# A change to a kernel

A Trainium2 kernel in raw Bass. Each change is traced through the code before it is run; then its result is given, and at the end why.

## The inputs

From the reference program:

~~~python
kernel_name = 'mk_seq_postln_d1_jaxref_r8_7c2ab9'
~~~

The reference program's inputs, by name, type and shape:

~~~text
L0_attn_x: float32 [8, 256, 256]
L0_attn_Wq: float32 [256, 256]
L0_attn_Wk: float32 [64, 256]
L0_attn_Wv: float32 [64, 256]
L0_attn_Wo: float32 [256, 256]
L0_ffn_gate_w: float32 [32, 256]
L0_ffn_w11: float32 [32, 128, 256]
L0_ffn_w33: float32 [32, 128, 256]
L0_ffn_w22: float32 [32, 256, 128]
L0_ffn_sw1: float32 [256, 256]
L0_ffn_sw2: float32 [256, 256]
L0_ffn_sw3: float32 [256, 256]
~~~

## The kernel

This version passes the check below. Parts that the changes do not touch are left out, as marked.

~~~python
from contextlib import ExitStack
import concourse.bass as bass
from concourse import mybir
F32 = mybir.dt.float32
F32R = mybir.dt.float32r
BF16 = mybir.dt.bfloat16
I32 = mybir.dt.int32
U32 = mybir.dt.uint32
ALU = mybir.AluOpType
ACT = mybir.ActivationFunctionType
AX = mybir.AxisListType
P = 128
BATCH, SEQ, DIM = 8, 256, 256
TOKENS = BATCH * SEQ
TILES = TOKENS // P
KC = DIM // P
HEADS, GROUPS, HD = 16, 4, 16
# ... lines 18 to 20 left out
EXPERTS, INTER = 32, 128
RGROUPS, TOPG, TOPK = 8, 4, 6
ROUTE_SCALE = 2.5
EPS = 1e-5
ROW = DIM + 2
REGION = TOKENS + P
SLOTS = TOKENS * TOPK // P + EXPERTS
# ... lines 28 to 34 stand in the diff
UNROLL = 8
C_ID, C_TRI, C_IOTA, C_REG, C_SLOT, C_END = 0, 128, 256, 288, 320, 321
def need(eng, semaphore, value):
    if not isinstance(value, int) or value > 0:
        eng.wait_ge(semaphore, value)
def need_apart(eng, semaphore, value, passed):
# ... lines 41 to 46 stand in the diff
        def sb(name, shape, dt=F32, where=ctx):
# ... lines 48 to 53 stand in the diff
        k_scratch = dram("k_scratch", [GROUPS, 4, HD, SEQ])
        routed = dram("routed", [EXPERTS * REGION + P, ROW])
        expert_out = dram("expert_out", [TOKENS * TOPK, DIM])
        x_sum = sb("x_sum", [P, TILES, DIM])
        x1T_all = sb("x1T_all", [P, KC, TOKENS])
        cst = sb("cst", [P, C_END])
        ident = cst[:, C_ID:C_ID + P]
# ... lines 61 to 64 left out
        wo_sb = sb("wo_sb", [P, GROUPS, DIM])
        gw_sb = sb("gw_sb", [P, KC, P])
        sw1_sb = sb("sw1_sb", [P, KC, DIM])
        sw3_sb = sb("sw3_sb", [P, KC, DIM])
        sw2_sb = sb("sw2_sb", [P, KC, DIM])
        attn_T = [sb(f"attn_T{i}", [P, GROUPS, SEQ]) for i in range(2)]
        resid = sb("resid", [P, 2, DIM])
        x1 = [sb(f"x1_{i}", [P, 2, DIM]) for i in range(2)]
        x1T = [sb(f"x1T_{i}", [P, KC, SEQ]) for i in range(2)]
        rows = sb("rows", [P, 2, TOPK, ROW])
        codes = sb("codes", [P, TILES, TOPK], I32)
        empty = sb("empty", [P, ROW])
        bn = sb("bn", [P, 2, 6])
        mv = sb("mv", [P, 2, 2])
        small = sb("small", [P, 8, 2])
# ... lines 80 to 105 left out
        before = sb("before", [P, EXPERTS])
# ... lines 107 to 109 left out
        slot_tab = sb("slot_tab", [1, 2, P], I32)
# ... lines 111 to 129 left out
        early.close()
        late = ctx
        out_t = out.rearrange("b s d -> (b s) d").rearrange("(t p) d -> t p d", p=P)
        w13_sb = sb("w13_sb", [P, EXPERTS, KC, 2 * INTER], F32, late)
        w2_sb = sb("w2_sb", [P, EXPERTS, DIM], F32, late)
# ... lines 135 to 148 stand in the diff
        late_loaded = sem("late_loaded")
        xt_loaded = [sem(f"xt_loaded{i}") for i in range(2)]
        xn_loaded = [sem(f"xn_loaded{i}") for i in range(2)]
        set_up = sem("set_up")
        pool_set_up = sem("pool_set_up")
        dve_passed, pool_passed, sp_passed = sem("dve_passed"), sem("pool_passed"), sem("sp_passed")
        q_projected, q_hi_ready, q_lo_ready = sem("q_projected"), sem("q_hi_ready"), sem("q_lo_ready")
        kv_projected, k_hi_ready, k_lo_ready = sem("kv_projected"), sem("k_hi_ready"), sem("k_lo_ready")
        v_copied = sem("v_copied")
        qk_stored = sem("qk_stored")
        qk_packed = [sem(f"qk_packed{i}") for i in range(2)]
        scores_ready, biased, probs_ready = sem("scores_ready"), sem("biased"), sem("probs_ready")
        pt_ready, pt_copied, pv_done = sem("pt_ready"), sem("pt_copied"), sem("pv_done")
        l_inv_ready, normed, wo_done = sem("l_inv_ready"), sem("normed"), sem("wo_done")
        ln_step, ln_root, x1_ready = sem("ln_step"), sem("ln_root"), sem("x1_ready")
        x1t_ready, x1t_copied, x1t_kept = sem("x1t_ready"), sem("x1t_copied"), sem("x1t_kept")
        logits_ready, gate_exp, gate_step, ranks_ready = (
            sem("logits_ready"), sem("gate_exp"), sem("gate_step"), sem("ranks_ready"))
        picks, first_copied = sem("picks"), sem("first_copied")
        rows_copied, scattered = sem("rows_copied"), sem("scattered")
        counts_ready, fin_step, slots_turned, tails_written = (
# ... lines 170 to 182 stand in the diff
            body(0, 0, 0, post=False, nxt=True)
            with eng.Fori(0, (BATCH - 2) // 2) as i:
                body(2 * i + 1, 1, i, post=True, nxt=True)
# ... lines 186 to 198 stand in the diff
            sp.dma_start(wk_sb[:], wk).then_inc(w_loaded, 16)
            sp.dma_start(wv_sb[:], wv).then_inc(w_loaded, 16)
            def load_xt(b, par):
                need(sp, kv_projected, b - 1)
                sp.dma_start(xt[par][:], xT[:, bass.ds(b * SEQ, SEQ)].rearrange("(c p) t -> p c t", p=P)
                             ).then_inc(xt_loaded[par], 16)
            def load_xn(b, par):
                need(sp, ln_step, LN_STEPS * (b - 2) + 1)
                sp.dma_start(xn[par][:], x[bass.ds(b * SEQ, SEQ), :].rearrange("(t p) d -> p t d", p=P)
                             ).then_inc(xn_loaded[par], 16)
            def pack(b, par, h):
                need_apart(sp, qk_packed[1 - par], 96 * (h + par), sp_passed)
# ... lines 211 to 224 left out
                src = q_scratch.rearrange("(i a) c d t -> a (c d) i t", a=2)
                for a in range(2):
                    for c1 in range(2):
                        r = 64 * a + 32 * c1
                        sp.dma_start(q_pack[par][r:r + 32].bitcast(F32), src[a]).then_inc(qk_packed[par], 16)
# ... lines 230 to 238 left out
            sp.dma_start(bias_sb[:], bias).then_inc(w_loaded, 16)
# ... lines 240 to 246 left out
            def keep_x1t(b, par):
                sp.wait_ge(x1t_copied, b + 1)
                sp.dma_start(x1T_all[:, :, bass.ds(b * SEQ, SEQ)], x1T[par][:]).then_inc(x1t_kept, 16)
            def body(b, par, h, post, nxt):
                if nxt:
                    if post:
                        load_xt(b + 1, 1 - par)
                    pack(b + 1, 1 - par, h + par)
                if post:
                    keep_x1t(b - 1, 1 - par)
                    if nxt:
                        load_xn(b + 1, 1 - par)
            attention_loop(sp, body)
            sp.wait_ge(ln_step, LN_STEPS * (BATCH - 1) + 1)
            sp.wait_ge(pv_done, 4 * BATCH)
            for c in range(4):
                e = slice(8 * c, 8 * c + 8)
                sp.dma_start(w13_sb[:, e], w13[:, e]).then_inc(late_loaded, 16)
            sp.dma_start(w2_sb[:], w2).then_inc(late_loaded, 16)
# ... lines 266 to 268 left out
            with sp.Fori(0, EXPERTS) as e:
                at = sp.value_load(tail_at[0:1, bass.ds(e, 1)], min_val=0, max_val=EXPERTS * REGION)
                sp.dma_start(routed[bass.ds(at, P), :], empty[:]).then_inc(tails_written, 16)
            sp.dma_start(routed[EXPERTS * REGION:EXPERTS * REGION + P, :], empty[:]).then_inc(tails_written, 16)
            sp.wait_ge(tails_written, 16 * (EXPERTS + 1))
            sp.wait_ge(scattered, 16 * 2 * TOPK * BATCH)
            sp.wait_ge(fin_step, 15)
# ... lines 276 to 311 stand in the diff
            def project_q(b, par, h):
                pe.wait_ge(xt_loaded[par], 16 * (h + 1))
                need(pe, q_lo_ready, b)
                need(pe, x1t_copied, b - 2)
                for m in range(2):
                    for c in range(KC):
                        last = pe.matmul(Q_BANK[:, SEQ * m:SEQ * m + SEQ], wq_sb[:, c, P * m:P * m + P],
                                         xt[par][:, c, :], start=(c == 0), stop=(c == KC - 1))
                last.then_inc(q_projected, 1)
            def project_kv(b, par):
                need(pe, picks, 2 * (b - 2))
                for c in range(KC):
                    pe.matmul(KV_BANK[0:GROUPS * HD, 0:SEQ], wk_sb[:, c, :], xt[par][:, c, :],
                              start=(c == 0), stop=(c == KC - 1))
                for t in range(2):
                    for c in range(KC):
                        last = pe.matmul(KV_BANK[:, SEQ + P * t:SEQ + P * t + P], xt[par][:, c, P * t:P * t + P],
                                         wv_sb[:, c, :], start=(c == 0), stop=(c == KC - 1))
                last.then_inc(kv_projected, 1)
# ... lines 331 to 339 left out
            def turn_probs(b, g, j):
# ... lines 341 to 345 left out
                if j < 2:
                    for r in (2 * j, 2 * j + 1):
                        for qb in range(2):
                            at = SEQ * (r % 2) + P * qb
                            last = pe.transpose(pb[:, at:at + P], probs[g % 2][qb][:, r, 0:P], ident)
                else:
                    for r in range(REP):
                        last = pe.transpose(pb[:, P * r:P * r + P], probs[g % 2][1][:, r, P:2 * P], ident)
                last.then_inc(pt_ready, 1)
            def values(b, par, g):
# ... lines 356 to 359 left out
                for bank_, lhs in ((O_BANK, v_sb[par]), (L_BANK, None)):
                    for kb, pT in ((0, pT0[g % 2]), (1, pT1[g % 2])):
                        for r in range(REP):
                            w = ones32[:] if lhs is None else lhs[:, kb, 32 * g:32 * g + 32]
                            last = pe.matmul(bank_[32 * r:32 * r + 32, P * kb:SEQ], w, pT[:, r, :],
                                             start=(kb == 0), stop=(kb == 1), skip_group_check=True)
                last.then_inc(pv_done, 1)
            def project_out(b, par):
                pe.wait_ge(normed, 4 * b + 4)
                pe.wait_ge(k_lo_ready, min(b + 3, BATCH) if isinstance(b, int) else b + 3)
                pe.wait_ge(v_copied, min(b + 3, BATCH) if isinstance(b, int) else b + 3)
                for t in range(2):
                    for g in range(GROUPS):
                        last = pe.matmul(KV_BANK[:, DIM * t:DIM * t + DIM], attn_T[par][:, g, P * t:P * t + P],
                                         wo_sb[:, g, :], start=(g == 0), stop=(g == GROUPS - 1))
                last.then_inc(wo_done, 1)
            def turn_x1(b, par):
                pe.wait_ge(x1_ready, 2 * b + 2)
                pe.wait_ge(q_lo_ready, min(b + 3, BATCH) if isinstance(b, int) else b + 3)
                for c in range(KC):
                    for t in range(2):
                        last = pe.transpose(Q_BANK[:, SEQ * c + P * t:SEQ * c + P * t + P],
                                            x1[par][:, t, P * c:P * c + P], ident)
                last.then_inc(x1t_ready, 1)
            def gate(b, par):
                pe.wait_ge(x1t_copied, b + 1)
                pe.wait_ge(ln_step, LN_STEPS * b + 1)
                for t in range(2):
                    for c in range(KC):
                        last = pe.matmul(KV_BANK[:, P * t:P * t + P], x1T[par][:, c, P * t:P * t + P],
                                         gw_sb[:, c, :], start=(c == 0), stop=(c == KC - 1))
                last.then_inc(logits_ready, 1)
            def ranks(b, par):
                pe.wait_ge(gate_step, GATE_STEPS * b + 22)
                for t in range(2):
                    at = KV_BANK[:, SEQ + EXPERTS * t:SEQ + EXPERTS * t + EXPERTS]
                    pe.matmul(at, tri[:], chosen[:, t, :], start=True, stop=False)
                    last = pe.matmul(at, ones_b[:], seen[par][t][:], start=False, stop=True)
                last.then_inc(ranks_ready, 1)
            def body(b, par, h, post, nxt):
                o = 1 - par
                for g in range(GROUPS):
                    for u in range(4):
                        if g < GROUPS - 1:
                            scores(b, par, h, g + 1, u)
                        elif nxt:
                            scores(b + 1, o, h + par, 0, u)
                        if u < 3:
                            turn_probs(b, g, u)
                        if g == 2 and u == 1 and post:
                            turn_x1(b - 1, o)
                    if g == 0:
                        if post:
                            values(b - 1, o, GROUPS - 1)
                        if nxt:
                            project_q(b + 1, o, h + par)
                            project_kv(b + 1, o)
                    if g == 1 and post:
                        project_out(b - 1, o)
                    if g == 2 and post:
                        gate(b - 1, o)
                    if g == 3 and post:
                        ranks(b - 1, o)
                    if g > 0:
                        values(b, par, g - 1)
# ... lines 425 to 436 left out
            pe.matmul(KV_BANK[:, 0:EXPERTS], ones_b[:], seen[0][0][:], start=True, stop=True).then_inc(counts_ready, 1)
            def shared(tb):
                n = 512
                for m in range(2):
                    need(pe, sh_act, 2 * tb - 1 + m)
                    for w, bk in ((sw1_sb, S_BANK[m]), (sw3_sb, T_BANK[m])):
                        for c in range(KC):
                            last = pe.matmul(bk[:], w[:, c, P * m:P * m + P], x1T_all[:, c, bass.ds(n * tb, n)],
                                             start=(c == 0), stop=(c == KC - 1))
                    last.then_inc(sh_up, 1)
                pe.wait_ge(sh_act, 2 * tb + 2)
                for t in range(4):
                    need(pe, sh_added, 4 * tb + t - 1)
                    for m in range(2):
                        last = pe.matmul((O_BANK, L_BANK)[t % 2][:, 0:DIM], sh_a[m][:, P * t:P * t + P],
                                         sw2_sb[:, m, :], start=(m == 0), stop=(m == 1))
                    last.then_inc(sh_down, 1)
            pe.wait_ge(x1t_kept, 16 * BATCH)
            shared(0)
            with pe.Fori(1, TOKENS // 512) as tb:
                shared(tb)
            pe.wait_ge(fin_step, 14)
            for k in range(2):
                last = pe.transpose(KV_BANK[0:1, P * k:P * k + P], fin[:, 6 + k:7 + k], ident)
            last.then_inc(slots_turned, 1)
# ... lines 462 to 506 stand in the diff
            def split_q(b):
                act.wait_ge(q_projected, b + 1)
                need(act, qk_stored, 128 * b)
                act.activation(q_hi[:].rearrange("p m t -> p (m t)"), Q_BANK[:], ACT.Copy, scale=QSCALE
                               ).then_inc(q_hi_ready, 1)
            def split_kv(b, par):
                act.wait_ge(kv_projected, b + 1)
                act.activation(k_hi[:], KV_BANK[0:GROUPS * HD, 0:SEQ], ACT.Copy).then_inc(k_hi_ready, 1)
                need(act, pv_done, 4 * (b - 1))
                act.activation(v_sb[par][:].rearrange("p t n -> p (t n)"), KV_BANK[:, SEQ:2 * SEQ], ACT.Copy
                               ).then_inc(v_copied, 1)
            def exps(b, g, u):
# ... lines 519 to 523 left out
                for r in range(2):
                    act.wait_ge(biased, 2 * unit + r + 1)
                    act.activation(probs[g % 2][qb][:, 2 * pair + r, :], s_neg[u][:, r, 0:n], ACT.Exp,
                                   bias=m_neg[:, u, r:r + 1], scale=-1.0).then_inc(probs_ready, 1)
# ... lines 528 to 537 left out
            def ln_first_root(b):
                act.wait_ge(ln_step, LN_STEPS * b + 6)
                act.activation(small[:, 1, :], small[:, 0, :], ACT.Ln).then_inc(ln_root, 1)
                act.wait_ge(ln_root, 2 * b + 1)
                act.activation(small[:, 2, :], small[:, 1, :], ACT.Exp, scale=-0.5).then_inc(ln_root, 1)
# ... lines 543 to 547 left out
            def gate_exps(b):
                act.wait_ge(logits_ready, b + 1)
                act.activation(e_neg[:], KV_BANK[:, 0:SEQ].rearrange("p (t e) -> p t e", e=P)[:, :, 0:EXPERTS],
                               ACT.Exp, scale=-1.0).then_inc(gate_exp, 1)
            def body(b, par, h, post, nxt):
                o = 1 - par
                for g in range(GROUPS):
                    if g == 2 and post:
                        ln_first_root(b - 1)
                    for u in range(4):
                        if g < GROUPS - 1:
                            exps(b, g + 1, u)
                        elif nxt:
                            exps(b + 1, 0, u)
                        if u < 3:
                            copy_pt(b, g, u)
                        if g == 2 and u == 1 and post:
                            copy_x1t(b - 1, o)
                    if g == 0 and nxt:
                        split_q(b + 1)
                        split_kv(b + 1, o)
                    if g == 2 and post:
                        gate_exps(b - 1)
# ... lines 571 to 574 left out
            attention_loop(act, body)
# ... lines 576 to 578 left out
            def shared(tb):
                for m in range(2):
                    act.wait_ge(sh_up, 2 * tb + m + 1)
                    need(act, sh_act, 2 * tb + m - 1)
                    act.activation(sh_g[m][:], S_BANK[m][:], ACT.Silu).then_inc(sh_silu, 1)
# ... lines 584 to 619 stand in the diff
            dve.memset(ones_b[:], 1.0).then_inc(set_up, 1)
            dve.memset(seen[0][0][:], 0.0).then_inc(set_up, 1)
            dve.memset(one_row[:], 1.0).then_inc(set_up, 1)
            for i in range(2):
                dve.memset(k_pack[i][P // 2:P, :, 0, :].bitcast(F32), 0.0).then_inc(set_up, 1)
# ... lines 625 to 627 left out
            def split_q(b):
                dve.wait_ge(q_hi_ready, b + 1)
                need(dve, qk_stored, 128 * b)
                dve.scalar_tensor_tensor(q_lo[:].rearrange("p m t -> p (m t)"), Q_BANK[:], QSCALE,
                                         q_hi[:].rearrange("p m t -> p (m t)").bitcast(F32),
                                         ALU.mult, ALU.subtract).then_inc(q_lo_ready, 1)
# ... lines 634 to 638 left out
            def bias_max(b, g, u):
# ... lines 640 to 644 left out
                for r in range(2):
                    dve.tensor_tensor_reduce(
                        out=s_neg[u][:, r, 0:n], in0=S_BANK[qb][:, n * r:n * r + n],
                        in1=bias_sb[:, REP * g + 2 * pair + r, SEQ - n:SEQ], scale=-1.0, scalar=BIG,
                        op0=ALU.add, op1=ALU.min, accum_out=m_neg[:, u, r:r + 1]).then_inc(biased, 1)
            def norm(b, par, g):
# ... lines 651 to 654 left out
                dve.reciprocal(l_inv[:], L_BANK[:, 0:SEQ]).then_inc(l_inv_ready, 1)
                dve.wait_ge(l_inv_ready, 4 * b + g + 1)
                dve.tensor_tensor(attn_T[par][:, g, :], O_BANK[:, 0:SEQ], l_inv[:], ALU.mult).then_inc(normed, 1)
            def ln_stats(b, par, h):
                n = LN_STEPS * b
# ... lines 660 to 662 left out
                dve.tensor_tensor(resid[:].rearrange("p t d -> p (t d)"), KV_BANK[:],
                                  xn[par][:].rearrange("p t d -> p (t d)"), ALU.add).then_inc(ln_step, 1)
                dve.wait_ge(ln_step, n + 1)
                for t in range(2):
                    dve.bn_stats(bn[:, t, :], resid[:, t, :]).then_inc(ln_step, 1)
                need_apart(dve, ln_step, n + 3, dve_passed)
                for t in range(2):
# ... lines 670 to 677 stand in the diff
                dve.wait_ge(semaphore, n + 2)
                dve.tensor_scalar(d, c, -0.5, 1.5, ALU.mult, ALU.add).then_inc(semaphore, 1)
                dve.wait_ge(semaphore, n + 3)
                dve.tensor_tensor(r, y, d, ALU.mult).then_inc(semaphore, 1)
# ... lines 682 to 688 stand in the diff
                    dve.tensor_scalar(x1[par][:, t, :], resid[:, t, :], mv[:, t, 0:1], small[:, 6, t:t + 1],
                                      ALU.subtract, ALU.mult).then_inc(x1_ready, 1)
            def router(b, par, part):
                n = GATE_STEPS * b
                done = [0]
# ... lines 694 to 696 left out
                def after(k):
                    need_apart(dve, gate_step, n + k, dve_passed)
                iota8 = iota[:, 0:RGROUPS]
                if part == 0:
                    dve.wait_ge(gate_exp, b + 1)
                    need(dve, gate_step, n)
                    op(1, dve.tensor_scalar(e_one[:], e_neg[:], 1.0, None, ALU.add))
# ... lines 704 to 768 left out
            def body(b, par, h, post, nxt):
                o = 1 - par
                for g in range(GROUPS):
                    if g == 2 and post:
                        ln_stats(b - 1, o, h - 1 + par)
                    for u in range(4):
                        if g < GROUPS - 1:
                            bias_max(b, g + 1, u)
                        elif nxt:
                            bias_max(b + 1, 0, u)
                        if g == 2 and u == 0 and post:
                            ln_apply(b - 1, o)
                        if g == 3 and u < 3 and post:
                            router(b - 1, o, u)
                    if g == 0:
                        if post:
                            norm(b - 1, o, GROUPS - 1)
                        if nxt:
                            split_q(b + 1)
                            split_k(b + 1)
                    if g > 0:
                        norm(b, par, g - 1)
                    if g == 3 and post:
                        router(b - 1, o, 3)
# ... lines 793 to 805 left out
            slot = cst[:, C_SLOT:C_SLOT + 1]
# ... lines 807 to 823 left out
            for k, f in enumerate(steps):
                need(dve, fin_step, k)
                f().then_inc(fin_step, 1)
            def shared(tb):
                for m in range(2):
                    dve.wait_ge(sh_silu, 2 * tb + m + 1)
                    need(dve, sh_down, 4 * tb)
                    dve.tensor_tensor(sh_a[m][:], T_BANK[m][:], sh_g[m][:], ALU.mult).then_inc(sh_act, 1)
                for t in range(4):
                    tile = x_sum[:, bass.ds(4 * tb + t, 1), :].rearrange("p a d -> p (a d)")
                    dve.wait_ge(sh_down, 4 * tb + t + 1)
                    dve.tensor_tensor(tile, (O_BANK, L_BANK)[t % 2][:, 0:DIM], tile, ALU.add).then_inc(sh_added, 1)
            dve.wait_ge(rows_copied, 4 * BATCH)
            shared(0)
            with dve.Fori(1, TOKENS // 512) as tb:
# ... lines 839 to 883 stand in the diff
            pool.memset(empty[:, DIM:DIM + 1].bitcast(I32), NO_ROW).then_inc(pool_set_up, 1)
            pool.memset(empty[:, DIM + 1:ROW], 0.0).then_inc(pool_set_up, 1)
            pool.iota(codes[:], [[P * TOPK, TILES], [1, TOPK]], base=0, channel_multiplier=TOPK
                      ).then_inc(pool_set_up, 1)
            def dispatch(b, par):
                need_apart(pool, x1_ready, 2 * b + 2, pool_passed)
                need_apart(pool, scattered, 16 * 2 * TOPK * b, pool_passed)
                pool.tensor_copy(x_sum[:, bass.ds(2 * b, 2), :], x1[par][:]).then_inc(rows_copied, 1)
                for t in range(2):
                    ins = pool.tensor_copy(rows[:, t, :, 0:DIM],
                                           x1[par][:, t, :].unsqueeze(1).to_broadcast([P, TOPK, DIM]))
# ... lines 895 to 898 left out
                pool.tensor_copy(rows[:, :, :, DIM:DIM + 1].bitcast(I32),
                                 codes[:, bass.ds(2 * b, 2), :].unsqueeze(3)).then_inc(rows_copied, 1)
                need_apart(pool, gate_step, GATE_STEPS * b + 18, pool_passed)
                pool.tensor_copy(rows[:, :, :, DIM + 1:ROW], weight[:].unsqueeze(3)).then_inc(rows_copied, 1)
                need_apart(pool, gate_step, GATE_STEPS * b + GATE_STEPS, pool_passed)
                need_apart(pool, rows_copied, 4 * b + 4, pool_passed)
                need_apart(pool, first_copied, b + 1, pool_passed)
                for t in range(2):
                    for j in range(TOPK):
                        pool.indirect_dma_start(
                            routed, bass.IndirectOffsetOnAxis(ap=position[:, t, j:j + 1], axis=0),
                            rows[:, t, j, :], None).then_inc(scattered, 16)
            pool.wait_ge(pool_set_up, 4)
            dispatch(0, 0)
            with pool.Fori(0, (BATCH - 2) // 2) as i:
# ... lines 914 to 928 stand in the diff
    c = np.zeros((P, C_END), np.float32)
    c[:, C_ID:C_ID + P] = np.eye(P)
    c[:, C_TRI:C_TRI + P] = np.triu(np.ones((P, P)), 1)
    c[:, C_IOTA:C_IOTA + EXPERTS] = np.arange(EXPERTS)
    c[:, C_REG:C_REG + EXPERTS] = np.arange(EXPERTS) * REGION
# ... lines 934 to 937 left out
    bias = -slopes[None, :, None] * root[:, None, :]
    return c, np.where(dist[:, None, :] >= 0, bias, np.float32(-1e30)).astype(np.float32)
def kernel(L0_attn_x, L0_attn_Wq, L0_attn_Wk, L0_attn_Wv, L0_attn_Wo, L0_ffn_gate_w,
# ... lines 941 to 954 left out
    consts, bias = _constants()
# ... lines 956 to 971 left out
~~~

## The check

Each version is built for the chip and then run in the instruction-level simulator with its race detector on. The run must end, and the outputs must be finite and agree with the reference within bounds. A version can fail by a data race, a semaphore race, a deadlock, NaN or inf, wrong values, a read of memory that it has not written, or a refusal by the build. The simulator fills memory that was never written with NaN and refuses most reads of bytes that still belong to an earlier tile.

## Change 1, to the kernel above

~~~diff
--- before.py
+++ after.py
@@ -28,7 +28,7 @@
 NO_ROW = 1 << 20
 LN_STEPS = 10
 GATE_STEPS = 24
-F_STEPS = 9
+F_STATS = 7
 W_LOADED = 16 * 10
 SET_UP = 9
 BIG = 3.0e38
@@ -41,6 +41,22 @@
     need(eng, semaphore, value)
     if not isinstance(value, int):
         eng.sem_inc(passed, 1)
+class Turn:
+    def __init__(self, eng, turn, slot=None):
+        keep = (lambda v: v) if isinstance(turn, int) else eng.snap
+        self.turn, self.slot = turn, slot
+        self.first = isinstance(turn, int) and turn == 0
+        self.counts = {-1: turn, 0: keep(turn + 1), 1: keep(turn + 2)}
+        self.counts16 = {d: keep(16 * self.counts[d]) for d in (-1, 0, 1)}
+    def exists(self, k, ahead):
+        at = self.slot if self.slot is not None else (k if self.first else UNROLL + k)
+        return 0 <= at + ahead < SLOTS
+    def wait(self, eng, semaphores, k, ahead, by=1, again=0):
+        at = k + ahead
+        d = at // UNROLL + again
+        if d < -1:
+            raise ValueError("not held in a register")
+        need(eng, semaphores[at % UNROLL], (self.counts16 if by == 16 else self.counts)[d])
 def build(nc, xT, x, wq, wk, wv, wo, bias, consts, gate_w, w13, w2, sw1, sw3, sw2, out):
     ctx, early = ExitStack(), ExitStack()
     with ctx:
@@ -48,6 +64,8 @@
             return where.enter_context(nc.sbuf_tensor(name, shape, dt))
         def sem(name):
             return ctx.enter_context(nc.semaphore(name))
+        def sems(name):
+            return [sem(f"{name}{k}") for k in range(UNROLL)]
         def dram(name, shape, dt=F32):
             return nc.dram_tensor(name, shape, dt, kind="Internal").ap()
         q_scratch = dram("q_scratch", [HEADS, 2, HD, SEQ])
@@ -135,14 +153,18 @@
         sh_g = [sb(f"sh_g{m}", [P, 512], F32, late) for m in range(2)]
         sh_a = [sb(f"sh_a{m}", [P, 512], F32, late) for m in range(2)]
         xg = [sb(f"xg{i}", [P, ROW], F32, late) for i in range(UNROLL)]
-        xgT = [sb(f"xgT{i}", [P, KC, P], F32, late) for i in range(2)]
-        eg = [sb(f"eg{i}", [P, INTER], F32, late) for i in range(2)]
+        xgT = [sb(f"xgT{i}", [P, KC, P], F32, late) for i in range(4)]
+        eg = [sb(f"eg{i}", [P, INTER], F32, late) for i in range(4)]
         ea = [sb(f"ea{i}", [P, INTER], F32, late) for i in range(2)]
         eaT = [sb(f"eaT{i}", [P, INTER], F32, late) for i in range(2)]
-        rows_y = [x1T_all[:, i, 0:TOPK * DIM] for i in range(2)]
-        y_sum = attn_T[1][:, 0, :]
-        f_out = [attn_T[0][:, i, :] for i in range(2)]
-        ey = [sb(f"ey{i}", [P, DIM], F32, late) for i in range(4)]
+        rows_y = [w13_sb[:, 3 * i:3 * i + 3].rearrange("p e c n -> p (e c n)") for i in range(4)]
+        f_out = w2_sb[:, 0:4].rearrange("p (k t) d -> p k t d", k=2)
+        f_resid = w2_sb[:, 4:6]
+        y_sum = w2_sb[:, 6, :]
+        f_bn = sb("f_bn", [P, 2, 2, 6])
+        f_mv = sb("f_mv", [P, 2, 2, 2])
+        f_small = sb("f_small", [P, 2, 8, 2])
+        ey = [rows[:, k // 4, k % 4, 0:DIM] for k in range(UNROLL)]
         bank = [ctx.enter_context(nc.psum_tensor(f"bank{i}", [P, 512], F32)) for i in range(8)]
         S_BANK, T_BANK, O_BANK, L_BANK, KV_BANK, Q_BANK = bank[0:2], bank[2:4], bank[4], bank[5], bank[6], bank[7]
         w_loaded = sem("w_loaded")
@@ -170,13 +192,13 @@
             sem("counts_ready"), sem("fin_step"), sem("slots_turned"), sem("tails_written"))
         sh_up, sh_silu, sh_act, sh_down, sh_added = (
             sem("sh_up"), sem("sh_silu"), sem("sh_act"), sem("sh_down"), sem("sh_added"))
-        xg_loaded = [sem(f"xg_loaded{i}") for i in range(UNROLL)]
-        xg_turned, xg_copied = sem("xg_turned"), sem("xg_copied")
-        gu_ready, e_silu, e_act = sem("gu_ready"), sem("e_silu"), sem("e_act")
-        ea_turned, ea_copied, e_down, ey_ready = sem("ea_turned"), sem("ea_copied"), sem("e_down"), sem("ey_ready")
-        ey_sent = [sem(f"ey_sent{i}") for i in range(4)]
-        yc_loaded = [sem(f"yc_loaded{i}") for i in range(2)]
-        f_step, f_root, f_done = sem("f_step"), sem("f_root"), sem("f_done")
+        xg_loaded, xg_turned, xg_copied = sems("xg_loaded"), sems("xg_turned"), sems("xg_copied")
+        gu_ready, e_silu, e_act = sems("gu_ready"), sems("e_silu"), sems("e_act")
+        ea_turned, ea_copied, e_down = sems("ea_turned"), sems("ea_copied"), sems("e_down")
+        ey_ready, ey_sent = sems("ey_ready"), sems("ey_sent")
+        y_loaded = [sem(f"y_loaded{i}") for i in range(4)]
+        f_summed, f_stat, f_root, f_fin, f_half, f_done = (
+            sem("f_summed"), sem("f_stat"), sem("f_root"), sem("f_fin"), sem("f_half"), sem("f_done"))
         out_stored = [sem(f"out_stored{i}") for i in range(2)]
         block = ctx.enter_context(nc.Block())
         def attention_loop(eng, body):
@@ -186,13 +208,20 @@
                 body(2 * i + 2, 0, i + 1, post=True, nxt=True)
             body(BATCH - 1, 1, (BATCH - 1) // 2, post=True, nxt=False)
         def slot_loop(eng, step):
-            for s in range(UNROLL):
-                step(s, s, 0)
+            for k in range(UNROLL):
+                step(k, Turn(eng, 0))
             with eng.Fori(1, SLOTS // UNROLL - 1) as i:
+                turn = Turn(eng, i)
                 for k in range(UNROLL):
-                    step(UNROLL * i + k, k, i)
+                    step(k, turn)
             for s in range(SLOTS - UNROLL, SLOTS + 2):
-                step(s, s % UNROLL, s // UNROLL)
+                step(s % UNROLL, Turn(eng, s // UNROLL, s))
+        def pair_loop(eng, body):
+            body(0, 0, 0)
+            with eng.Fori(0, (TILES // 2 - 2) // 2) as i:
+                body(2 * i + 1, 1, i)
+                body(2 * i + 2, 0, i + 1)
+            body(TILES // 2 - 1, 1, TILES // 4 - 1)
         @block.sync
         def _(sp):
             sp.dma_start(wq_sb[:], wq).then_inc(w_loaded, 16)
@@ -276,36 +305,45 @@
             def load_slot(s, k, turn):
                 at = sp.value_load(slot_tab[0:1, 0, bass.ds(s, 1)], min_val=0, max_val=EXPERTS * REGION)
                 if turn is not None:
-                    sp.wait_ge(ey_sent[k % 4], 16 * (turn * (UNROLL // 4) + k // 4 - 1))
+                    sp.wait_ge(ey_sent[k], turn)
                 sp.dma_start(xg[k][:], routed[bass.ds(at, P), :]).then_inc(xg_loaded[k], 16)
             sp.wait_ge(sh_added, 16)
             for k in range(UNROLL):
                 load_slot(k, k, None)
             with sp.Fori(1, SLOTS // UNROLL) as i:
+                sent = sp.snap(16 * i)
                 for k in range(UNROLL):
-                    load_slot(UNROLL * i + k, k, i)
-            for k in range(4):
-                sp.wait_ge(ey_sent[k], 16 * SLOTS // 4)
+                    load_slot(UNROLL * i + k, k, sent)
+            for k in range(UNROLL):
+                sp.wait_ge(ey_sent[k], 16 * SLOTS // UNROLL)
             y_view = expert_out.rearrange("(t p j) d -> t p (j d)", p=P, j=TOPK)
-            def load_y(t, k, again):
-                if again:
-                    sp.wait_ge(f_step, F_STEPS * (t - 2) + 1)
-                sp.dma_start(rows_y[k], y_view[bass.ds(t, 1)].rearrange("a p n -> (a p) n")
-                             ).then_inc(yc_loaded[k], 16)
-            def store(t, k):
-                sp.wait_ge(f_done, t + 1)
-                sp.dma_start(out_t[bass.ds(t, 1)].rearrange("a p d -> (a p) d"), f_out[k]
-                             ).then_inc(out_stored[k], 16)
+            def load_y(p, par, again=True):
+                for t in range(2):
+                    if again:
+                        if t == 0:
+                            sp.wait_ge(f_stat, F_STATS * (p - 2) + 1)
+                        else:
+                            sp.wait_ge(f_summed, p - 1)
+                    sp.dma_start(rows_y[2 * par + t], y_view[bass.ds(2 * p + t, 1)].rearrange("a p n -> (a p) n")
+                                 ).then_inc(y_loaded[2 * par + t], 16)
+            def store(p, par):
+                sp.wait_ge(f_half, p + 1)
+                sp.wait_ge(f_done, p + 1)
+                sp.dma_start(out_t[bass.ds(2 * p, 2)].rearrange("t p d -> p t d"), f_out[:, par]
+                             ).then_inc(out_stored[par], 16)
             load_y(0, 0, False)
             load_y(1, 1, False)
-            with sp.Fori(0, TILES // 2 - 1) as i:
-                for k in range(2):
-                    store(2 * i + k, k)
-                    load_y(2 * i + k + 2, k, True)
+            load_y(2, 0)
+            with sp.Fori(0, TILES // 4 - 2) as i:
+                load_y(2 * i + 3, 1)
+                store(2 * i, 0)
+                load_y(2 * i + 4, 0)
+                store(2 * i + 1, 1)
+            load_y(TILES // 2 - 1, 1)
+            for p in range(TILES // 2 - 4, TILES // 2):
+                store(p, p % 2)
             for k in range(2):
-                store(TILES - 2 + k, k)
-            for k in range(2):
-                sp.wait_ge(out_stored[k], 16 * TILES // 2)
+                sp.wait_ge(out_stored[k], 16 * TILES // 4)
         @block.tensor
         def _(pe):
             pe.wait_ge(w_loaded, W_LOADED)
@@ -462,45 +500,62 @@
             pe.wait_ge(fin_step, 15)
             pe.wait_ge(late_loaded, 16 * 5)
             pe.wait_ge(sh_added, TILES)
-            def turn_rows(s, k, turn):
-                pe.wait_ge(xg_loaded[k], 16 * (turn + 1))
-                need(pe, xg_copied, s - 1)
-                bk = (KV_BANK, Q_BANK)[k % 2]
+            def turn_rows(k, turn, ahead):
+                at = (k + ahead) % UNROLL
+                turn.wait(pe, xg_loaded, k, ahead, 16)
                 for c in range(KC):
-                    last = pe.transpose(bk[:, P * c:P * c + P], xg[k][:, P * c:P * c + P], ident)
-                last.then_inc(xg_turned, 1)
-            def gate_up(s, k):
-                e = pe.value_load(slot_tab[0:1, 1, bass.ds(s, 1)], min_val=0, max_val=EXPERTS - 1)
-                pe.wait_ge(xg_copied, s + 1)
-                need(pe, e_act, s - 1)
+                    last = pe.transpose((KV_BANK, Q_BANK)[at % 2][:, P * c:P * c + P],
+                                        xg[at][:, P * c:P * c + P], ident)
+                last.then_inc(xg_turned[at], 1)
+            def gate_up(k, turn, e):
+                turn.wait(pe, xg_copied, k, 0)
                 for c in range(KC):
-                    last = pe.matmul(S_BANK[k % 2][:, 0:2 * INTER], xgT[k % 2][:, c, :],
+                    last = pe.matmul(S_BANK[k % 2][:, 0:2 * INTER], xgT[k % 4][:, c, :],
                                      w13_sb[:, bass.ds(e, 1), c, :].rearrange("p a n -> p (a n)"),
                                      start=(c == 0), stop=(c == KC - 1))
-                last.then_inc(gu_ready, 1)
-                return e
-            def turn_act(s, k):
-                pe.wait_ge(e_act, s + 1)
-                need(pe, ea_copied, s - 1)
-                pe.transpose(T_BANK[k % 2][:, 0:P], ea[k % 2][:], ident).then_inc(ea_turned, 1)
-            def down(s, k, e=None):
-                e = pe.value_load(slot_tab[0:1, 1, bass.ds(s, 1)], min_val=0, max_val=EXPERTS - 1)
-                pe.wait_ge(ea_copied, s + 1)
-                need(pe, ey_ready, s - 1)
-                pe.matmul((O_BANK, L_BANK)[k % 2][:, 0:DIM], eaT[k % 2][:],
+                last.then_inc(gu_ready[k], 1)
+            def turn_act(k, turn):
+                at = (k - 1) % UNROLL
+                turn.wait(pe, e_act, k, -1)
+                pe.transpose(T_BANK[at % 2][:, 0:P], ea[at % 2][:], ident).then_inc(ea_turned[at], 1)
+            def down(k, turn, e):
+                at = (k - 2) % UNROLL
+                turn.wait(pe, ea_copied, k, -2)
+                pe.matmul((O_BANK, L_BANK)[at % 2][:, 0:DIM], eaT[at % 2][:],
                           w2_sb[:, bass.ds(e, 1), :].rearrange("p a n -> p (a n)"),
-                          start=True, stop=True).then_inc(e_down, 1)
-            def step(s, k, turn):
-                if not isinstance(s, int) or s < SLOTS:
-                    gate_up(s, k)
-                if not isinstance(s, int) or s + 1 < SLOTS:
-                    turn_rows(s + 1, (k + 1) % UNROLL, turn + (k + 1) // UNROLL)
-                if not isinstance(s, int) or s >= 2:
-                    down(s - 2, (k - 2) % UNROLL)
-                if not isinstance(s, int) or 1 <= s <= SLOTS:
-                    turn_act(s - 1, (k - 1) % UNROLL)
-            turn_rows(0, 0, 0)
+                          start=True, stop=True).then_inc(e_down[at], 1)
+            def expert_of(slot):
+                return pe.value_load(slot_tab[0:1, 1, bass.ds(slot, 1)], min_val=0, max_val=EXPERTS - 1)
+            experts = {}
+            def step(k, turn):
+                slot = UNROLL * turn.turn + k
+                if k == 0 and turn.exists(k, 0):
+                    experts.clear()
+                if turn.exists(k, 0):
+                    experts[k] = expert_of(slot)
+                    gate_up(k, turn, experts[k])
+                if turn.exists(k, 2):
+                    turn_rows(k, turn, 2)
+                if turn.exists(k, -2):
+                    if k < 2:
+                        e = expert_of(slot - 2)
+                    else:
+                        e = experts[k - 2]
+                    down(k, turn, e)
+                if turn.exists(k, -1):
+                    turn_act(k, turn)
+            for k in range(2):
+                turn_rows(k, Turn(pe, 0), 0)
             slot_loop(pe, step)
+            def final(p, par, h):
+                pe.wait_ge(y_loaded[2 * par + 1], 16 * (h + 1))
+                need(pe, f_done, p - 1)
+                tile = x_sum[:, bass.ds(2 * p + 1, 1), :].rearrange("p a d -> p (a d)")
+                for j in range(TOPK + 1):
+                    src = rows_y[2 * par + 1][:, DIM * j:DIM * j + DIM] if j < TOPK else tile
+                    last = pe.matmul(S_BANK[par][:, 0:DIM], ident, src, start=(j == 0), stop=(j == TOPK))
+                last.then_inc(f_summed, 1)
+            pair_loop(pe, final)
         @block.scalar
         def _(act):
             act.preload_act_table_set("natural_log_exp_and_others")
@@ -584,36 +639,48 @@
             shared(0)
             with act.Fori(1, TOKENS // 512) as tb:
                 shared(tb)
-            def step(s, k, turn):
-                loop = not isinstance(s, int)
-                if loop or s < SLOTS:
-                    act.wait_ge(gu_ready, s + 1)
-                    need(act, e_act, s - 1)
-                    act.activation(eg[k % 2][:], S_BANK[k % 2][:, 0:INTER], ACT.Silu).then_inc(e_silu, 1)
-                if loop or s + 1 < SLOTS:
-                    act.wait_ge(xg_turned, s + 2)
-                    need(act, gu_ready, s)
-                    act.activation(xgT[(k + 1) % 2][:].rearrange("p c t -> p (c t)"),
-                                   (KV_BANK, Q_BANK)[(k + 1) % 2][:, 0:DIM], ACT.Copy).then_inc(xg_copied, 1)
-                if loop or s >= 2:
-                    k2 = (k - 2) % UNROLL
-                    act.wait_ge(e_down, s - 1)
-                    turn2 = turn if k >= 2 else turn - 1
-                    need(act, ey_sent[k2 % 4], 16 * (2 * turn2 + k2 // 4))
-                    act.activation(ey[k2 % 4][:], (O_BANK, L_BANK)[k2 % 2][:, 0:DIM], ACT.Copy,
-                                   scale=xg[k2][:, DIM + 1:DIM + 2]).then_inc(ey_ready, 1)
-            act.wait_ge(xg_turned, 1)
-            act.activation(xgT[0][:].rearrange("p c t -> p (c t)"), KV_BANK[:, 0:DIM], ACT.Copy
-                           ).then_inc(xg_copied, 1)
+            def copy_rows(k, turn, ahead):
+                at = (k + ahead) % UNROLL
+                turn.wait(act, xg_turned, k, ahead)
+                act.activation(xgT[at % 4][:].rearrange("p c t -> p (c t)"),
+                               (KV_BANK, Q_BANK)[at % 2][:, 0:DIM], ACT.Copy).then_inc(xg_copied[at], 1)
+            def step(k, turn):
+                if k >= UNROLL - 2 and turn.exists(k, 0):
+                    turn.wait(act, ey_sent, k, 0, 16, again=-1)
+                if turn.exists(k, 0):
+                    turn.wait(act, gu_ready, k, 0)
+                    act.activation(eg[k % 4][:], S_BANK[k % 2][:, 0:INTER], ACT.Silu).then_inc(e_silu[k], 1)
+                if turn.exists(k, -2):
+                    at = (k - 2) % UNROLL
+                    turn.wait(act, e_down, k, -2)
+                    if k >= 2:
+                        turn.wait(act, ey_sent, k, -2, 16, again=-1)
+                    act.activation(ey[at], (O_BANK, L_BANK)[at % 2][:, 0:DIM], ACT.Copy,
+                                   scale=xg[at][:, DIM + 1:DIM + 2]).then_inc(ey_ready[at], 1)
+                if turn.exists(k, 2):
+                    copy_rows(k, turn, 2)
+            for k in range(2):
+                copy_rows(k, Turn(act, 0), 0)
             slot_loop(act, step)
-            def final_root(t):
-                act.wait_ge(f_step, F_STEPS * t + 5)
-                act.activation(small[:, 1, 0:1], small[:, 0, 0:1], ACT.Ln).then_inc(f_root, 1)
-                act.wait_ge(f_root, 2 * t + 1)
-                act.activation(small[:, 2, 0:1], small[:, 1, 0:1], ACT.Exp, scale=-0.5).then_inc(f_root, 1)
+            def final_apply(p, par, h):
+                act.wait_ge(f_fin, 5 * p + 5)
+                need(act, out_stored[par], 16 * h)
+                for t, src in enumerate((f_resid[:, par, :], S_BANK[par][:, 0:DIM])):
+                    last = act.activation(f_out[:, par, t, :], src, ACT.Identity, scale=f_small[:, par, 6, t:t + 1],
+                                          bias=f_small[:, par, 7, t:t + 1])
+                    if t == 0:
+                        last.then_inc(f_half, 1)
+                last.then_inc(f_done, 1)
+            def final(p, par, h):
+                act.wait_ge(f_stat, F_STATS * p + F_STATS)
+                act.activation(f_small[:, par, 1, :], f_small[:, par, 0, :], ACT.Ln).then_inc(f_root, 1)
+                act.wait_ge(f_root, 2 * p + 1)
+                act.activation(f_small[:, par, 2, :], f_small[:, par, 1, :], ACT.Exp, scale=-0.5).then_inc(f_root, 1)
+                if not isinstance(p, int) or p > 0:
+                    final_apply(p - 1, 1 - par, h - 1 + par)
             act.preload_act_table_set("natural_log_exp_and_others")
-            with act.Fori(0, TILES) as t:
-                final_root(t)
+            pair_loop(act, final)
+            final_apply(TILES // 2 - 1, 1, TILES // 4 - 1)
         @block.vector
         def _(dve):
             dve.memset(ones32[:], 1.0).then_inc(set_up, 1)
@@ -670,8 +737,8 @@
                     dve.bn_aggr(mv[:, t, :], bn[:, t, :]).then_inc(ln_step, 1)
                 dve.wait_ge(ln_step, n + 5)
                 dve.tensor_scalar(small[:, 0, :], mv[:, :, 1], EPS, None, ALU.add).then_inc(ln_step, 1)
-            def polish(semaphore, n, w):
-                v, y, a, c, d, r = (small[:, k, 0:w] for k in (0, 2, 3, 4, 5, 6))
+            def polish(semaphore, n, cols, w):
+                v, y, a, c, d, r = (cols[:, k, 0:w] for k in (0, 2, 3, 4, 5, 6))
                 dve.tensor_tensor(a, y, y, ALU.mult).then_inc(semaphore, 1)
                 dve.wait_ge(semaphore, n + 1)
                 dve.tensor_tensor(c, a, v, ALU.mult).then_inc(semaphore, 1)
@@ -682,7 +749,7 @@
                 dve.wait_ge(semaphore, n + 4)
             def ln_apply(b, par):
                 dve.wait_ge(ln_root, 2 * b + 2)
-                polish(ln_step, LN_STEPS * b + 6, 2)
+                polish(ln_step, LN_STEPS * b + 6, small, 2)
                 need(dve, x1t_ready, b)
                 need(dve, rows_copied, 4 * b)
                 for t in range(2):
@@ -839,45 +906,44 @@
                 shared(tb)
             dve.wait_ge(slots_turned, 1)
             dve.tensor_copy(slot_tab[0:1].rearrange("a k s -> a (k s)"), KV_BANK[0:1, 0:2 * P]).then_inc(fin_step, 1)
-            def step(s, k, turn):
-                loop = not isinstance(s, int)
-                if loop or s < SLOTS:
-                    dve.wait_ge(e_silu, s + 1)
-                    need(dve, ea_turned, s - 1)
-                    dve.tensor_tensor(ea[k % 2][:], S_BANK[k % 2][:, INTER:2 * INTER], eg[k % 2][:], ALU.mult
-                                      ).then_inc(e_act, 1)
-                if loop or 1 <= s <= SLOTS:
-                    k1 = (k - 1) % 2
-                    dve.wait_ge(ea_turned, s)
-                    need(dve, e_down, s - 2)
-                    dve.tensor_copy(eaT[k1][:], T_BANK[k1][:, 0:P]).then_inc(ea_copied, 1)
+            def step(k, turn):
+                if turn.exists(k, 0):
+                    turn.wait(dve, e_silu, k, 0)
+                    dve.tensor_tensor(ea[k % 2][:], S_BANK[k % 2][:, INTER:2 * INTER], eg[k % 4][:], ALU.mult
+                                      ).then_inc(e_act[k], 1)
+                if turn.exists(k, -1):
+                    at = (k - 1) % UNROLL
+                    turn.wait(dve, ea_turned, k, -1)
+                    dve.tensor_copy(eaT[at % 2][:], T_BANK[at % 2][:, 0:P]).then_inc(ea_copied[at], 1)
             slot_loop(dve, step)
-            def final(t, k, h):
-                n = F_STEPS * t
-                dve.wait_ge(yc_loaded[k], 16 * (h + 1))
-                need(dve, f_done, t)
-                need(dve, f_step, n)
-                dve.tensor_reduce(y_sum, rows_y[k].rearrange("p (j d) -> p d j", j=TOPK), AX.X, ALU.add
-                                  ).then_inc(f_step, 1)
-                dve.wait_ge(f_step, n + 1)
-                dve.tensor_tensor(resid[:, 0, :], y_sum, x_sum[:, bass.ds(t, 1), :].rearrange("p a d -> p (a d)"),
-                                  ALU.add).then_inc(f_step, 1)
-                dve.wait_ge(f_step, n + 2)
-                dve.bn_stats(bn[:, 0, :], resid[:, 0, :]).then_inc(f_step, 1)
-                need_apart(dve, f_step, n + 3, dve_passed)
-                dve.bn_aggr(mv[:, 0, :], bn[:, 0, :]).then_inc(f_step, 1)
-                dve.wait_ge(f_step, n + 4)
-                dve.tensor_scalar(small[:, 0, 0:1], mv[:, 0, 1:2], EPS, None, ALU.add).then_inc(f_step, 1)
-                dve.wait_ge(f_root, 2 * t + 2)
-                polish(f_step, n + 5, 1)
-                need(dve, out_stored[k], 16 * h)
-                dve.tensor_scalar(f_out[k], resid[:, 0, :], mv[:, 0, 0:1], small[:, 6, 0:1],
-                                  ALU.subtract, ALU.mult).then_inc(f_done, 1)
-            final(0, 0, 0)
-            final(1, 1, 0)
-            with dve.Fori(1, TILES // 2) as h:
-                for k in range(2):
-                    final(2 * h + k, k, h)
+            def final_stage2(p, par):
+                dve.wait_ge(f_root, 2 * p + 2)
+                polish(f_fin, 5 * p, f_small[:, par], 2)
+                dve.scalar_tensor_tensor(f_small[:, par, 7, :], f_mv[:, par, :, 0], -1.0, f_small[:, par, 6, :],
+                                         ALU.mult, ALU.mult).then_inc(f_fin, 1)
+            def final(p, par, h):
+                n = F_STATS * p
+                tile = x_sum[:, bass.ds(2 * p, 1), :].rearrange("p a d -> p (a d)")
+                dve.wait_ge(y_loaded[2 * par], 16 * (h + 1))
+                need(dve, f_stat, n)
+                dve.tensor_reduce(y_sum, rows_y[2 * par].rearrange("p (j d) -> p d j", j=TOPK), AX.X, ALU.add
+                                  ).then_inc(f_stat, 1)
+                dve.wait_ge(f_stat, n + 1)
+                need(dve, f_done, p - 1)
+                dve.tensor_tensor(f_resid[:, par, :], y_sum, tile, ALU.add).then_inc(f_stat, 1)
+                dve.wait_ge(f_summed, p + 1)
+                dve.bn_stats(f_bn[:, par, 1, :], S_BANK[par][:, 0:DIM]).then_inc(f_stat, 1)
+                dve.wait_ge(f_stat, n + 2)
+                dve.bn_stats(f_bn[:, par, 0, :], f_resid[:, par, :]).then_inc(f_stat, 1)
+                need_apart(dve, f_stat, n + 4, dve_passed)
+                for t in range(2):
+                    dve.bn_aggr(f_mv[:, par, t, :], f_bn[:, par, t, :]).then_inc(f_stat, 1)
+                dve.wait_ge(f_stat, n + 6)
+                dve.tensor_scalar(f_small[:, par, 0, :], f_mv[:, par, :, 1], EPS, None, ALU.add).then_inc(f_stat, 1)
+                if not isinstance(p, int) or p > 0:
+                    final_stage2(p - 1, 1 - par)
+            pair_loop(dve, final)
+            final_stage2(TILES // 2 - 1, 1)
         @block.gpsimd
         def _(pool):
             pool.memset(empty[:, 0:DIM], 0.0).then_inc(pool_set_up, 1)
@@ -914,15 +980,16 @@
                 dispatch(2 * i + 1, 1)
                 dispatch(2 * i + 2, 0)
             dispatch(BATCH - 1, 1)
-            def send(s, k):
-                need_apart(pool, ey_ready, s + 1, pool_passed)
+            def send(k, count):
+                need_apart(pool, ey_ready[k], count, pool_passed)
                 pool.indirect_dma_start(
                     expert_out, bass.IndirectOffsetOnAxis(ap=xg[k][:, DIM:DIM + 1].bitcast(I32), axis=0),
-                    ey[k % 4][:], None, bounds_check=TOKENS * TOPK - 1, oob_is_err=False
-                ).then_inc(ey_sent[k % 4], 16)
+                    ey[k], None, bounds_check=TOKENS * TOPK - 1, oob_is_err=False
+                ).then_inc(ey_sent[k], 16)
             with pool.Fori(0, SLOTS // UNROLL) as i:
+                count = pool.snap(i + 1)
                 for k in range(UNROLL):
-                    send(UNROLL * i + k, k)
+                    send(k, count)
 _OUT = (BATCH, SEQ, DIM)
 def _constants():
     import numpy as np
~~~

### Trace

1. Hunks in order.
 - `F_STEPS` becomes `F_STATS = 7`.
 - A class `Turn` holds per-turn counts, and `sems` makes eight semaphores per name.
 - `xgT` and `eg` go to four buffers. `ey` becomes slices of `rows`, `rows_y` slices of `w13_sb`, and `f_out`, `f_resid`, `y_sum` slices of `w2_sb`. `f_bn`, `f_mv`, `f_small` are new.
 - Slot semaphores are split by slot mod 8; final ones are renamed.
 - `slot_loop` is rewritten and `pair_loop` added.
 - SP: slot loads wait on `ey_sent[k]`; loads and stores go by pairs.
 - PE: slot steps lose several waits; `final` sums odd tiles into `S_BANK`.
 - ACT: new step order, `final_apply`. DVE: new step, `final`, `final_stage2`; `polish` takes columns. Pool: `send` by `ey_ready[k]`.

2. Constants. SLOTS = 12288/128 + 32 = 128, so there are 16 turns. `slot_loop` runs turn 0, turns 1 to 14, then s = 120 to 129. At s = 128, `exists(0,0)` is false, and ahead -1 and -2 name 127 and 126. At s = 129 only slot 127 remains, for ahead -2. PE then takes `expert_of(slot - 2)`, 126 and 127. Each slot is done once per stage.

3. Counts. Slot 8t+k is the (t+1)th increment of its semaphore. `counts[0]` is t+1. For k = 6, ahead 2, d = 1 gives t+2; for k = 0, ahead -2, d = -1 gives t. With `again=-1` the value is 16t, the sends before this use. At t = 0 that is integer 0 and is skipped. The `ValueError` needs d < -1; `again=-1` is only used with k >= 2 or ahead 0, so it is never reached.

4. PE lost `need(pe, e_act, s - 1)`. Can `gate_up(s)` overwrite `S_BANK[s%2]` early? `turn_act(s-2)` ran in step s-1 and waited for `e_act` of s-2, which itself followed `e_silu`. Both readers are done. `T_BANK`: `turn_act(s-1)` follows `down(s-3)`, which waited for `ea_copied` of s-3. `KV`/`Q`: `turn_rows(s+2)` follows `gate_up(s)`, which waited for `xg_copied` of s.

5. PE also lost `need(pe, ey_ready, s - 1)`. `down(s-2)` writes O or L, last read by ACT for slot s-4. ACT step s-2 issues silu(s-2), ey(s-4), then `copy_rows` of slot s; PE has waited for that `xg_copied`. The Trainium skill's PSUM page says the ScalarE queue is strict FIFO, and its semaphore rule fires an engine-attached increment on completion. The PSUM read of an earlier ACT instruction therefore lies before it. This is the only slot-loop wait resting on ACT order alone.

6. SBUF reuse in slots. `eg[s%4]`: ACT step s-2 waited for `e_down` of s-4, behind `ea_copied`, `ea_turned` and `e_act` of s-4. `xgT[(s+2)%4]`: reader `gate_up(s-2)`; ACT waited for `gu_ready` of s. `ea[s%2]`: DVE waited for `ea_turned` of s-2. `eaT`: `ea_turned` of s-1 follows `down(s-3)` on PE, whose matmuls complete in program order by the TensorE page. All hold.

7. `ey[at]`: for slots k = 0 to 5 the wait stands just before the write; for 6 and 7 it is made at step k = 6 or 7, before the write in the next turn. `xg[k]` is reloaded after 16i on `ey_sent[k]`, so its index, scale and transposes were read. `rows` is a main-context tensor; its scatter DMAs are waited for by SP (`scattered`) before slot loads, which precede ACT's work. Slices k//4, k%4 are disjoint.

8. Deadlock in slots? PE step s wants `xg_loaded` of s+2; SP needs `ey_sent` of s-6; ACT produced that ey in step s-4 from `down(s-6)`, PE step s-4. All lie behind. ACT's e_down(s-2) needs DVE step s-1, which needs `turn_act(s-2)` of PE step s-1. No cycle.

9. Space. xgT +2048 bytes, eg +1024, ey -4096, new tiles 96+32+128: it shrinks.

10. Aliases. `rows_y[3]` ends at expert 12; each is 3×2×256 = 1536 = 6×256 elements. SP overwrites weights only after all `ey_sent[k]` reach 256, after every down projection. `f_resid`, `y_sum` and `f_out` are written behind `y_loaded`.

11. Final pairs: p = 0, then i = 0..2 gives 1..6, then 7. For p = 7, h = 3, and `y_loaded` needs 64; each has four loads. SP loads 0,1,2, then 3,4,5,6, then 7; stores 0 to 3, then 4 to 7. `out_stored` ends at 64 each, matching 16*16//4.

12. `f_stat` increments: reduce, add, two bn_stats, two bn_aggr, tensor_scalar = 7. Waits n+1, n+2, n+4, n+6 cover the producers. `f_fin`: polish 4, plus one = 5. `f_root`: two per pair. Reload of even rows waits 7(p-2)+1, odd rows `f_summed` p-1; both cover the readers.

13. `S_BANK[par]` in `final(p)`: PE waits `f_done` >= p-1, so apply(p-2) has read it, and that came after DVE's bn_stats. DVE's add into `f_resid[par]` waits the same; the t=0 read signals `f_half`, but the later `f_done` follows in ACT's FIFO. The store, needing written data, waits both. Columns 6 and 7 of `f_small[par]` are also covered by `f_done`; column 2 by ACT's earlier `f_fin` wait for p-2; `f_mv` by DVE's own `f_stat` waits.

14. Cycle at the end? DVE final(p) needs f_summed, needing apply(p-2), which ACT makes in final(p-1) after `stage2(p-2)` in DVE final(p-1). store(0) needs pair 1, already loaded; apply(2) needs store(0) only. It advances.

15. Values and legality. The identity matmul over six fp32 slices plus the tile sums them; start at j = 0, stop at 6, within 1 KiB of a bank. Identity with scale r and bias -mean·r equals the normalisation. The ScalarE page puts identity-type functions in every set. The Vector operation has no two PSUM inputs.

16. Weighing: no fault found. The riskiest access is `down` overwriting O/L while ACT could still read slot s-4; it closes by `turn.wait(pe, xg_copied, k, 0)` with ACT's ey placed before `copy_rows`. The forecast is a pass, with some doubt over how the race detector credits same-engine order.

Verdict before the run: it passes the check (chance of passing: 82 in 100).

### Result

The version failed with a data race.

~~~text
PsumBankConflict: PSUM bank conflict (core 0): PE WRITE(bank5) and the earlier Activation READ(bank5) both use PSUM bank 5, partitions 0-31, and nothing orders them: the earlier instruction is Activation instruction #798 and engine PE is only synchronized with Activation instructions through #797.
Prior Instruction I-4088 : ACT Activation wait:S[ey_sent5]>=240 out=[dt.float32@rows_set+1806:[[3096, 128], [1, 256]]] in=[dt.float32@bank5_set:[[512, 128], [1, 256]], 0, dt.float32@xg5_set+257:[[258, 128], [1, 1]], 0] func=ActivationFunctionType.Copy  update:S[ey_ready5]++1
Current Instruction I-2989 :  PE Matmult out=[dt.float32@bank5_set:[[512, 128], [1, 256]]] in=[dt.float32@w2_sb_set:R[PE_tmp_2987][[8192, 128], [1, 256]], dt.float32@eaT1_set:[[128, 128], [1, 128]]] start_tensor_calc=True stop_tensor_calc=True tile_size=(128, 128) tile_position=(0, 0)  update:S[e_down7]++1
~~~

## Trying a fix

The PE write is `down` for slot 127 (`e_down7`, bank5 is `L_BANK`). The read is ACT's `ey` copy for slot 125: `ey_sent5>=240` is turn 15. Step 5 of the trace credits `xg_copied`, but at step 129 `exists(k, 0)` is false, so `gate_up` and its wait are gone. The last one, at step 127, covers ACT only through step 125. `ea_copied` of 127 reaches back to `e_silu` of 127, and ACT issues that silu (#797) just before the slot 125 copy (#798). Dropping `need(pe, ey_ready, s - 1)` set this off. At step 128 that chain still covers slot 124. The repair must order the last `down` behind slot 125's copy; waiting on `ey_ready` four slots back wherever `gate_up` is absent does that and leaves the looped steps alone.

~~~diff
--- before.py
+++ after.py
@@ -542,4 +542,6 @@
                     else:
                         e = experts[k - 2]
+                    if not turn.exists(k, 0):
+                        turn.wait(pe, ey_ready, k, -4)
                     down(k, turn, e)
                 if turn.exists(k, -1):
~~~

Steps 128 and 129 give `at` of -4 and -3, so d is -1 and PE waits for 16 on `ey_ready[4]` and `ey_ready[5]`, the counts of slots 124 and 125. Those copies need only earlier down projections and sends, so no cycle forms, and no later increment exists. The final pairs had not been cleared by the failing run; recounting their waits shows no second fault, but they carry the remaining risk. Chance of passing: 86 in 100.

The patched version passed the check.

The run confirms that the new wait removes the conflict and that the final pairs pass; the patched version was not run on a chip. The patch cures the fault. It keeps the change, except that it puts the dropped wait back in the two drain steps. Slot 124's wait is already implied, so only slot 125's adds order. The forecast's "need only earlier down projections and sends" is false: ACT first issues the Silu of slot 127, which needs `gu_ready[7]` from `gate_up` at step 127.

## Why change 1 failed

The deciding rule is the one on the Trainium skill's PSUM page: guard PSUM by bank and quadrant. Before the change, `down(s)` waited for s - 1 increments of the single `ey_ready`, so slot s-2's copy out of the same bank had completed, in the drain steps as well. By that rule a chip is exposed too: overlap raises a collision, and a late read takes slot 127's result; neither was run on a chip.

The trace in hindsight. Step 5 asserted "PE has waited for that `xg_copied`" for every s, with no tail trip run, although step 2 had already recorded that `exists(0,0)` is false at s = 128. Writing out the two drain trips would have shown that the first still closes by DVE's order and the second does not, having no later Silu behind the copy. Step 16 repeated the false closing line and moved the remaining doubt to how the detector credits same-engine order, while the pair here has no ordering path at all.

To carry over. When a direct bank-reuse wait is dropped because another stage's wait implies it, run the drain trips in which that stage is skipped, and check that the remaining chain reaches the bank's last reader, or a later compute instruction in its engine's issue order.
